# A change to a kernel

A Trainium2 kernel in raw Bass. Each change is traced through the code before it is run; then its result is given, and at the end why.

## The inputs

From the reference program:

~~~python
kernel_name = 'mk_macaron_d2_jaxref_r8_a1f1e8'
~~~

The reference program's inputs, by name, type and shape:

~~~text
L0_attn_x: float32 [4, 1024, 128]
L0_attn_Wq: float32 [128, 128]
L0_attn_Wk: float32 [128, 128]
L0_attn_Wv: float32 [128, 128]
L0_attn_Wo: float32 [128, 128]
L0_ffn_Wr: float32 [128, 4]
L0_ffn_br: float32 [4]
L0_ffn_We1: float32 [4, 128, 512]
L0_ffn_be1: float32 [4, 512]
L0_ffn_We2: float32 [4, 512, 128]
L0_ffn_be2: float32 [4, 128]
L1_attn_Wq: float32 [128, 128]
L1_attn_bq: float32 [128]
L1_attn_Wk: float32 [128, 128]
L1_attn_bk: float32 [128]
L1_attn_Wv: float32 [128, 128]
L1_attn_bv: float32 [128]
L1_attn_Wo: float32 [128, 128]
L1_attn_bo: float32 [128]
L1_attn_beta: float32 [16]
L1_attn_t: float32 [16]
L1_attn_ln_w: float32 [128]
L1_attn_ln_b: float32 [128]
L1_ffn_w_gate: float32 [128, 8]
L1_ffn_w_g: float32 [8, 128, 176]
L1_ffn_w_u: float32 [8, 128, 176]
L1_ffn_w_d: float32 [8, 176, 128]
~~~

## The kernel

This version passes the check below. Parts that the changes do not touch are left out, as marked.

~~~python
from contextlib import ExitStack
import numpy as np
import concourse.bass as bass
from concourse import mybir
F32 = mybir.dt.float32
F16 = mybir.dt.float16
BF16 = mybir.dt.bfloat16
I32 = mybir.dt.int32
ALU = mybir.AluOpType
ACT = mybir.ActivationFunctionType
AX = mybir.AxisListType
P = 128
B, T, D = 4, 1024, 128
H, DH = 16, 8
TOK = B * T
NT = TOK // P
TT = T // P
HEADS = B * H
CH = 512
NCH = TOK // CH
# ... lines 21 to 23 left out
E1, M1 = 8, 176
KT1 = E1 * M1 // P
SPLIT = 3
# ... lines 27 to 30 left out
WSCALE = 64.0
class Chain:
    def __init__(self, eng, sem, base=0):
        self.eng, self.sem, self.n = eng, sem, base
# ... lines 35 to 38 left out
class Mem:
    def __init__(self, nc, ctx, tag):
        self.nc, self.ctx, self.tag, self.sems = nc, ctx, tag, []
    def sb(self, name, shape, dt=F32):
        return self.ctx.enter_context(self.nc.sbuf_tensor(f"{self.tag}_{name}", shape, dt))
    def ps(self, name, shape, dt=F32):
        return self.ctx.enter_context(self.nc.psum_tensor(f"{self.tag}_{name}", shape, dt))
    def sem(self, name):
        self.sems.append(self.ctx.enter_context(self.nc.semaphore(f"{self.tag}_{name}")))
        return self.sems[-1]
# ... lines 49 to 57 left out
def ln_transposed(nc, tag, X, XNT, ident, add_to_x=False, split=None, router=None):
    G = 4
    GT = NT // G
    with ExitStack() as ctx:
# ... lines 62 to 71 left out
        dve_chain, xn_ready, turned, evacuated = (m.sem(x) for x in ("chain", "xnr", "turned", "evac"))
        x_added, high_done, low_done = (m.sem(x) for x in ("xadd", "high", "low"))
        rstd_ready = m.sem("rstdr")
        if router:
            wr, router_in, router_loads, score = router
            psr = m.ps("psr", score.shape)
        routed, scored = m.sem("routed"), m.sem("scored")
        with nc.Block() as block:
            @block.vector
            def _(dve):
                def statistics(g):
                    for k in range(g * GT, (g + 1) * GT):
                        nc.vector.bn_stats(stats[:, k, :], X[:, k, :]).then_inc(stats_done, 1)
# ... lines 85 to 89 left out
                    nc.vector.tensor_scalar(ve[:, tiles], mv[:, tiles, 1], LN_EPS, None, ALU.add).then_inc(ve_ready, 1)
                def normalise(g):
# ... lines 92 to 94 left out
                    link = Chain(dve, dve_chain, 3 * g)
# ... lines 96 to 101 left out
                    for k in range(g * GT, (g + 1) * GT):
                        nc.vector.tensor_scalar(xn[:, k, :], X[:, k, :], mv[:, k, 0:1], rstd[:, k:k + 1],
                                                ALU.subtract, ALU.mult).then_inc(xn_ready, 1)
# ... lines 105 to 111 left out
            def _(pool):
                def low(c):
# ... lines 114 to 116 left out
                    nc.gpsimd.tensor_tensor(XL[:, cols], XNT[:, cols], XH[:, cols], ALU.subtract).then_inc(low_done, 1)
                def add(k):
                    pool.wait_ge(xn_ready, k + 1)
                    nc.gpsimd.tensor_tensor(X[:, k, :], X[:, k, :], xn[:, k, :], ALU.add).then_inc(x_added, 1)
# ... lines 121 to 127 left out
            def _(act):
                nc.scalar.preload_act_table_set("natural_log_exp_and_others")
                def evacuate(c):
                    act.wait_ge(turned, c + 1)
# ... lines 132 to 135 left out
                for g in range(G):
# ... lines 137 to 140 left out
                    nc.scalar.activation(rs[:, tiles], rs[:, tiles], ACT.Exp, scale=-0.5).then_inc(rs_ready, 1)
# ... lines 142 to 146 left out
                if router:
                    act.wait_ge(routed, 1)
                    nc.scalar.activation(score[:], psr[:], ACT.Copy).then_inc(scored, 1)
            @block.tensor
            def _(pe):
                def route(c):
# ... lines 153 to 155 left out
                    if c == NCH - 1:
# ... lines 157 to 159 left out
                for c in range(NCH):
# ... lines 161 to 165 left out
                    last.then_inc(turned, 1)
                    if router and c >= 2:
                        route(c - 2)
                if router:
                    route(NCH - 2)
                    route(NCH - 1)
        m.clear_sems()
def first_argmax(link, nc, onehot, score, top, pref, eq, rank, n):
    link(nc.vector.tensor_reduce(top[:], score[:], AX.X, ALU.max))
    link(nc.vector.tensor_tensor(eq[:], score[:], top[:].unsqueeze(2).broadcast_to([P, NT, n]), ALU.is_equal))
    link(nc.vector.tensor_tensor(pref[:], eq[:], rank[:].unsqueeze(1).broadcast_to([P, NT, n]), ALU.mult))
    link(nc.vector.tensor_reduce(eq[:, :, 0], pref[:], AX.X, ALU.max))
    link(nc.vector.tensor_tensor(onehot[:], pref[:], eq[:, :, 0:1].broadcast_to([P, NT, n]), ALU.is_equal))
def load_ffn0(m, w, sem):
# ... lines 180 to 183 left out
    def load(eng):
        eng.dma_start(wr[:], w["Wr"]).then_inc(sem, 16)
        eng.dma_start(br[:], w["br"].unsqueeze(0).broadcast_to([P, E0])).then_inc(sem, 16)
        eng.dma_start(b1[:], w["be1T"]).then_inc(sem, 16)
        eng.dma_start(b2[:], w["be2"].unsqueeze(0).broadcast_to([P, E0, D])).then_inc(sem, 16)
    return (b1, b2, wr, br), load
FFN0_LOADS = 16 * 4
def load_ffn1(m, w, sem):
    wgate = m.sb("wgate", [P, E1])
# ... lines 193 to 198 left out
def split_weights(nc, tag, pairs, stacks, cleared):
    with ExitStack() as ctx:
# ... lines 201 to 204 left out
        with nc.Block() as block:
            @block.gpsimd
            def _(pool):
                clear_stacks(pool, *stacks, cleared)
# ... lines 209 to 213 left out
            def _(act):
                for n, (_, _, high, _) in enumerate(pairs):
                    act.wait_ge(loaded[n], 16)
                    nc.scalar.activation(high[:], raw[n][:], ACT.Copy, scale=WSCALE).then_inc(high_done, 1)
            @block.vector
            def _(dve):
                for n, (_, _, high, low) in enumerate(pairs):
                    dve.wait_ge(high_done, n + 1)
                    nc.vector.scalar_tensor_tensor(low[:], raw[n][:], WSCALE, high[:], ALU.mult, ALU.subtract)\
                        .then_inc(low_done, 1)
        m.clear_sems()
def s_at(c, e):
    return E0 * c + e if isinstance(c, int) else None
def ffn0(nc, tag, X, split, score, rank, w, parts, weights_in):
    with ExitStack() as ctx:
        m = Mem(nc, ctx, tag)
        top = m.sb("top", [P, NT])
        eq = m.sb("eq", [P, NT, E0])
        pref = m.sb("pref", [P, NT, E0])
# ... lines 233 to 239 left out
        psh = m.ps("psh", [P, 4, CH])
        psy = m.ps("psy", [P, 2, 4, D])
        chain = m.sem("chain")
# ... lines 243 to 246 left out
        with nc.Block() as block:
            @block.gpsimd
            def _(pool):
                def low(s, e):
                    pool.wait_ge(relu_done, FT0 * s + 1)
                    nc.gpsimd.tensor_tensor(hidl[:, e % 2, 0, :], hid[:, 0, :], hidh[:, e % 2, 0, :],
                                            ALU.subtract).then_inc(low_pool, 1)
                for e in range(E0):
                    low(e, e)
                with pool.Fori(1, NCH) as c:
# ... lines 257 to 259 left out
            def _(pe):
                pe.wait_ge(weights_in, FFN0_LOADS)
                def hidden(c, e):
                    for j in range(FT0):
                        if e or not isinstance(c, int):
                            pe.wait_ge(relu_done, FT0 * (E0 * c + e - 1) + j + 1)
                        high, low = (part[:, e, j * P:(j + 1) * P] for part in (w1h, w1l))
                        xh, xl = (part[:, bass.ds(c * CH, CH)] for part in (XH, XL))
# ... lines 268 to 270 left out
                def output(c, e):
# ... lines 272 to 276 left out
                    for q in range(4):
                        for j in range(FT0):
                            high, low = (part[:, e % 2, j, q * P:(q + 1) * P] for part in (hidh, hidl))
# ... lines 280 to 284 left out
                def chunk(c, first):
                    hidden(c, 0)
                    if not first:
# ... lines 288 to 292 left out
                with pe.Fori(1, NCH) as c:
                    chunk(c, False)
                output(NCH - 1, E0 - 1)
            @block.scalar
            def _(act):
                act.wait_ge(weights_in, FFN0_LOADS)
                def relu(c, e, j):
# ... lines 300 to 303 left out
                    if e or not isinstance(c, int):
# ... lines 305 to 309 left out
                    nc.scalar.activation(hidh[:, e % 2, j, :], psh[:, j, :], ACT.Relu, bias=bias,
                                         scale=1.0 / WSCALE)
                    nc.scalar.activation(hid[:, j, :], psh[:, j, :], ACT.Relu, bias=bias,
                                         scale=1.0 / WSCALE).then_inc(relu_done, 1)
# ... lines 314 to 316 left out
                with act.Fori(1, NCH) as c:
# ... lines 318 to 321 left out
            def _(dve):
                dve.wait_ge(weights_in, FFN0_LOADS)
                link = Chain(dve, chain)
                link(nc.vector.tensor_tensor(score[:], score[:], br[:].unsqueeze(1).broadcast_to([P, NT, E0]), ALU.add))
                first_argmax(link, nc, mask, score, top, pref, eq, rank, E0)
                def low(c, e):
                    for j in range(1, FT0):
                        dve.wait_ge(relu_done, FT0 * (E0 * c + e) + j + 1)
                        nc.vector.tensor_tensor(hidl[:, e % 2, j, :], hid[:, j, :], hidh[:, e % 2, j, :], ALU.subtract)\
                            .then_inc(low_done, 1)
                def bias(c, e):
                    for q in range(4):
                        if e:
                            dve.wait_ge(added, 8 * (E0 * c + e - 1) + 4 + q + 1)
                        nc.vector.scalar_tensor_tensor(X[:, 4 * c + q, :], b2[:, e, :], mask[:, 4 * c + q, e:e + 1],
                                                       X[:, 4 * c + q, :], ALU.mult, ALU.add).then_inc(added, 1)
                def add(c, e):
                    dve.wait_ge(y_done, E0 * c + e + 1)
                    for q in range(4):
                        dve.wait_ge(added, 8 * (E0 * c + e) + q + 1)
                        nc.vector.scalar_tensor_tensor(X[:, 4 * c + q, :], psy[:, e % 2, q, :],
                                                       masky[:, 4 * c + q, e:e + 1], X[:, 4 * c + q, :],
                                                       ALU.mult, ALU.add).then_inc(added, 1)
                def chunk(c):
                    for e in range(E0):
                        low(c, e)
                        if e:
                            add(c, e - 1)
                        else:
                            add(c - 1, E0 - 1)
                        bias(c, e)
                low(0, 0)
                link(nc.vector.tensor_scalar(masky[:], mask[:], 0.5 / WSCALE, None, ALU.mult))
                link(nc.vector.tensor_scalar(mask[:], mask[:], 0.5, None, ALU.mult))
                bias(0, 0)
                for e in range(1, E0):
                    low(0, e)
                    add(0, e - 1)
                    bias(0, e)
                with dve.Fori(1, NCH) as c:
                    chunk(c)
                add(NCH - 1, E0 - 1)
        m.clear_sems()
def ffn1(nc, tag, X, spare, split, score, ident, rank, w, parts, weights_in, out=None):
    with ExitStack() as ctx:
# ... lines 367 to 370 left out
        rest = m.sb("rest", [P, NT, E1])
        top = m.sb("top", [P, NT])
        top2 = m.sb("top2", [P, NT])
        eq = m.sb("eq", [P, NT, E1])
        pref = m.sb("pref", [P, NT, E1])
        one1 = m.sb("one1", [P, NT, E1])
        one2 = m.sb("one2", [P, NT, E1])
        pr = m.sb("pr", [P, 4, NT])
        gate = m.sb("gate", [P, NT, E1])
        gate3 = m.sb("gate3", [P, NT, 96], BF16)
        gateT = m.sb("gateT", [96, TOK], BF16)
        identb = m.sb("identb", [P, P], BF16)
        sg = m.sb("sg", [P, 2, CH])
        su = m.sb("su", [P, 2, CH])
        hid = m.sb("hid", [P, 4, CH])
        hidh, hidl = ((m.sb(n, [P, KT1, CH], F16), buf[:, 0:KT1 * CH // 2].bitcast(F16)
                       .rearrange("p (k n) -> p k n", n=CH)) for n, buf in zip(("hidh", "hidl"), spare))
        psg = m.ps("psg", [P, 2, CH])
# ... lines 389 to 399 stand in the diff
            with eng.Fori(1, NCH // 2) as pair:
                for p in range(2):
                    body(2 * pair + p, p)
        def s_min(s):
            return s if isinstance(s, int) else KT1
        def bank(p, k):
            return (KT1 * p + k) % 2
        with nc.Block() as block:
            if out is not None:
                @block.sync
                def _(sp):
                    for c in range(NCH):
                        sp.wait_ge(added, 4 * c + 4)
                        sp.dma_start(out[:, 4 * c:4 * c + 4, :], X[:, 4 * c:4 * c + 4, :]).then_inc(saved, 16)
                    sp.wait_ge(saved, 16 * NCH)
            @block.gpsimd
            def _(pool):
                nc.gpsimd.memset(gate3[:], 0.0).then_inc(cleared, 1)
                def low(c, p, k):
                    s = KT1 * c + k
                    pool.wait_ge(high_done, s + 1)
                    nc.gpsimd.tensor_tensor(hidl[p][:, k, :], hid[:, k % 4, :], hidh[p][:, k, :], ALU.subtract)\
                        .then_inc(low_done, 1)
                def chunk(c, p):
                    for k in range(KT1):
                        low(c, p, k)
                chunks(pool, chunk)
# ... lines 427 to 442 stand in the diff
                    if s_min(s) >= 2:
                        pe.wait_ge(silu_done, s - 1)
                        pe.wait_ge(su_done, s - 1)
                        pe.wait_ge(hid_done, s - 1)
                    xh, xl = (part[:, bass.ds(c * CH, CH)] for part in (XH, XL))
                    for out, highs, lows, done in ((psg, wgh, wgl, g_done), (psu, wuh, wul, u_done)):
                        high, low = (part[:, k * P:(k + 1) * P] for part in (highs, lows))
# ... lines 450 to 455 stand in the diff
                    pe.wait_ge(low_done, KT1 * c + KT1)
                    if not (isinstance(c, int) and c == 0):
                        pe.wait_ge(added, 4 * c)
                    for q in range(4):
                        for k in range(KT1):
                            high, low = (part[p][:, k, q * P:(q + 1) * P] for part in (hidh, hidl))
                            nc.tensor.matmul(psy[:, q, :], high, wdh[:, k, :], start=(k == 0), stop=False)
                            nc.tensor.matmul(psy[:, q, :], high, wdl[:, k, :], start=False, stop=False)
                            last = nc.tensor.matmul(psy[:, q, :], low, wdh[:, k, :], start=False,
                                                    stop=(k == KT1 - 1))
                    last.then_inc(y_done, 1)
# ... lines 467 to 484 stand in the diff
                    act.wait_ge(g_done, s + 1)
                    if s_min(s) >= 2:
                        act.wait_ge(su_done, s - 1)
                    nc.scalar.activation(sg[:, b, :], psg[:, b, :], ACT.Silu, scale=1.0 / WSCALE)\
                        .then_inc(silu_done, 1)
                def high(c, p, k):
                    act.wait_ge(hid_done, KT1 * c + k + 1)
                    if k == 0 and not (isinstance(c, int) and c < 2):
                        act.wait_ge(y_done, c - 1)
                    nc.scalar.activation(hidh[p][:, k, :], hid[:, k % 4, :], ACT.Copy).then_inc(high_done, 1)
# ... lines 495 to 500 stand in the diff
                            high(c - 1, 1 - p, KT1 - 1)
                chunks(act, chunk)
                high(NCH - 1, 1, KT1 - 1)
            @block.vector
# ... lines 505 to 529 stand in the diff
                    dve.wait_ge(silu_done, s + 1)
                    dve.wait_ge(u_done, s + 1)
                    if s_min(s) >= 2:
                        dve.wait_ge(hid_done, s - 1)
                    nc.vector.tensor_tensor(su[:, b, :], psu[:, b, :], sg[:, b, :], ALU.mult)\
                        .then_inc(su_done, 1)
                    dve.wait_ge(m_done, s + 1)
                    dve.wait_ge(su_done, s + 1)
                    if s_min(s) >= 3:
                        dve.wait_ge(low_done, s - 2)
                    nc.vector.tensor_tensor(hid[:, k % 4, :], psm[:, b, :], su[:, b, :], ALU.mult)\
                        .then_inc(hid_done, 1)
                def add(c):
                    dve.wait_ge(y_done, c + 1)
                    for q in range(4):
                        nc.vector.scalar_tensor_tensor(X[:, 4 * c + q, :], psy[:, q, :], 1.0 / WSCALE,
                                                       X[:, 4 * c + q, :], ALU.mult, ALU.add).then_inc(added, 1)
# ... lines 547 to 552 stand in the diff
                add(NCH - 1)
        m.clear_sems()
def load_attention(m, w, sem, biased):
    wqT, wkT, wvT, woT = (m.sb(f"w{n}T{int(biased)}", [P, D]) for n in "qkvo")
    bq, bv, bo, lw, lb = (m.sb(n, [P, 2 if n == "bq" else D]) if biased else None
                          for n in ("bq", "bv", "bo", "lw", "lb"))
    def load(eng):
        for dst, name in ((wqT, "WqT"), (wkT, "WkT"), (wvT, "WvT"), (woT, "WoT")):
            eng.dma_start(dst[:], w[name]).then_inc(sem, 16)
        if biased:
            eng.dma_start(bq[:, 0:1], w["bq"].unsqueeze(1)).then_inc(sem, 16)
            eng.dma_start(bq[:, 1:2], w["bk"].unsqueeze(1)).then_inc(sem, 16)
            for dst, name in ((bv, "bv"), (bo, "bo"), (lw, "ln_w"), (lb, "ln_b")):
                eng.dma_start(dst[:], w[name].unsqueeze(0).broadcast_to([P, D])).then_inc(sem, 16)
    return (wqT, wkT, wvT, bq, bv, woT, bo, lw, lb), load
ATTENTION_LOADS = (16 * 4, 16 * 10)
def project(nc, tag, XNT, V, qd, kd, w, weights_in, biased, ones, paired=False):
    wqT, wkT, wvT, bq, bv = w[:5]
    with ExitStack() as ctx:
        m = Mem(nc, ctx, tag)
        parts = m.sb("parts", [P, 4, SPLIT, CH], BF16)
        rest = m.sb("rest", [P, 4, CH])
        psq = m.ps("psq", [P, 4, CH])
        psv = m.ps("psv", [P, 2, 4, D])
        q_done, hi_done, rest_done, mid_done, lo_done = (m.sem(x) for x in ("qd", "hi", "rest", "mid", "lo"))
# ... lines 578 to 580 left out
        pieces = range(2 * NCH)
        def stores(i):
            return 32 if paired and i % 2 == 0 else 16
        with nc.Block() as block:
            @block.sync
            def _(sp):
                for i in pieces:
                    c, n = divmod(i, 2)
                    b, half = divmod(c, 2)
                    sp.wait_ge(lo_done, i + 1)
                    heads = slice(b * H, (b + 1) * H)
                    if paired and n == 0:
                        for g in range(2):
                            lo = g * CH + half * CH // 2
# ... lines 595 to 597 left out
                    else:
                        sp.dma_start((qd, kd)[n][:, heads, :, half * CH:(half + 1) * CH]
                                     .rearrange("s h d t -> (h d) s t"), parts[:, i % 4]).then_inc(stored[i % 4], 16)
                for r in range(4):
                    sp.wait_ge(stored[r], stores(r) * (2 * NCH // 4))
            @block.tensor
            def _(pe):
                pe.wait_ge(weights_in, loads)
                for c in range(NCH):
# ... lines 607 to 622 left out
            def _(act):
# ... lines 624 to 630 left out
                def middle(i):
                    act.wait_ge(rest_done, i + 1)
                    nc.scalar.activation(parts[:, i % 4, 1, :], rest[:, i % 4, :], ACT.Copy).then_inc(mid_done, 1)
# ... lines 634 to 639 left out
            def _(dve):
                dve.wait_ge(weights_in, loads)
                nc.vector.memset(V[:, :, :, DH:DH + 1], ones).then_inc(ones_set, 1)
                def rest_of(i):
# ... lines 644 to 646 left out
                    nc.vector.scalar_tensor_tensor(rest[:, i % 4, :], psq[:, i % 4, :],
                                                   bq[:, i % 2:i % 2 + 1] if biased else 0.0,
                                                   parts[:, i % 4, 0, :], ALU.add, ALU.subtract).then_inc(rest_done, 1)
                def low(i):
                    dve.wait_ge(mid_done, i + 1)
                    nc.vector.tensor_tensor(parts[:, i % 4, 2, :], rest[:, i % 4, :], parts[:, i % 4, 1, :],
                                            ALU.subtract).then_inc(lo_done, 1)
                def values(c):
                    dve.wait_ge(v_done, c + 1)
                    for q in range(4):
# ... lines 657 to 659 left out
                        if biased:
                            nc.vector.tensor_tensor(out, src, bv[:].rearrange("p (h d) -> p h d", d=DH), ALU.add)\
# ... lines 662 to 664 left out
                for c in range(NCH):
# ... lines 666 to 672 left out
                low(2 * NCH - 1)
                values(NCH - 1)
        m.clear_sems()
def project_out(nc, tag, X, F, ident, w, weights_in, normed):
# ... lines 677 to 679 left out
    with ExitStack() as ctx:
# ... lines 681 to 689 left out
        ptr = m.ps("ptr", [P, 2, CH])
        psy = m.ps("psy", [P, 2, 4, D])
        turned, copied, y_done, added, chain, ve_ready, ln_var, rs_ready = (
            m.sem(x) for x in ("turned", "copied", "yd", "added", "chain", "ve", "lnv", "rsr"))
# ... lines 694 to 696 left out
        with nc.Block() as block:
            @block.tensor
            def _(pe):
                pe.wait_ge(weights_in, loads)
                def turn(c):
# ... lines 702 to 705 left out
                    last.then_inc(turned, 1)
                turn(0)
                for c in range(NCH):
                    if c + 1 < NCH:
# ... lines 710 to 718 left out
            def _(act):
                def copy(c):
                    act.wait_ge(turned, c + 1)
# ... lines 722 to 724 left out
                for c in range(NCH):
                    copy(c)
                for g in range(G if normed else 0):
                    tiles = slice(g * GT, (g + 1) * GT)
# ... lines 729 to 731 left out
                    nc.scalar.activation(rs[:, tiles], rs[:, tiles], ACT.Exp, scale=-0.5).then_inc(rs_ready, 1)
            if normed:
                @block.gpsimd
                def _(pool):
                    pool.wait_ge(weights_in, loads)
                    for g in range(G):
                        tiles = slice(g * GT, (g + 1) * GT)
                        nc.gpsimd.tensor_tensor(X[:, tiles, :], X[:, tiles, :],
                                                lb[:].unsqueeze(1).broadcast_to([P, GT, D]), ALU.add)\
                            .then_inc(lb_added, 1)
                        pool.wait_ge(centred, (g + 1) * GT)
                        nc.gpsimd.tensor_tensor(y[:, tiles, :], y[:, tiles, :],
                                                lw[:].unsqueeze(1).broadcast_to([P, GT, D]), ALU.mult)\
                            .then_inc(weighted, 1)
            @block.vector
            def _(dve):
                dve.wait_ge(weights_in, loads)
                def add(c):
                    dve.wait_ge(y_done, c + 1)
                    tiles = slice(4 * c, 4 * c + 4)
                    if normed:
                        nc.vector.tensor_tensor(y[:, tiles, :], psy[:, c % 2],
                                                bo[:].unsqueeze(1).broadcast_to([P, 4, D]), ALU.add).then_inc(added, 1)
                    else:
                        nc.vector.tensor_tensor(X[:, tiles, :], psy[:, c % 2], X[:, tiles, :], ALU.add)\
                            .then_inc(added, 1)
                def statistics(g):
# ... lines 759 to 764 left out
                    tiles = slice(g * GT, (g + 1) * GT)
                    dve.wait_ge(mv_done, (g + 1) * GT)
                    nc.vector.tensor_scalar(ve[:, tiles], mv[:, tiles, 1], LN_EPS, None, ALU.add).then_inc(ve_ready, 1)
                def centre(g):
                    tiles = slice(g * GT, (g + 1) * GT)
                    dve.wait_ge(ve_ready, g + 1)
                    dve.wait_ge(rs_ready, g + 1)
                    link = Chain(dve, chain, 4 * g)
                    link(nc.vector.tensor_tensor(t1[:, tiles], rs[:, tiles], rs[:, tiles], ALU.mult))
                    link(nc.vector.tensor_tensor(t1[:, tiles], t1[:, tiles], ve[:, tiles], ALU.mult))
                    link(nc.vector.tensor_scalar(t1[:, tiles], t1[:, tiles], -0.5, 1.5, ALU.mult, ALU.add))
                    link(nc.vector.tensor_tensor(rstd[:, tiles], rs[:, tiles], t1[:, tiles], ALU.mult))
                    for k in range(g * GT, (g + 1) * GT):
                        nc.vector.tensor_scalar(y[:, k, :], y[:, k, :], mv[:, k, 0:1], rstd[:, k:k + 1],
                                                ALU.subtract, ALU.mult).then_inc(centred, 1)
                def add_normed(g):
                    tiles = slice(g * GT, (g + 1) * GT)
                    dve.wait_ge(lb_added, g + 1)
                    dve.wait_ge(weighted, g + 1)
                    nc.vector.tensor_tensor(X[:, tiles, :], X[:, tiles, :], y[:, tiles, :], ALU.add)\
                        .then_inc(x_added, 1)
                if not normed:
                    for c in range(NCH):
                        add(c)
# ... lines 789 to 801 left out
def load_stacks(eng, Q, K, qd, kd, g, sem):
    for i in range(SPLIT):
        rows = slice(i * SPLIT * DH, (i + 1) * SPLIT * DH)
        eng.dma_start(Q[rows, :], qd[:, g]).then_inc(sem, 16)
        eng.dma_start(K[rows, :], kd[i, g].unsqueeze(0).broadcast_to([SPLIT, DH, T])).then_inc(sem, 16)
# ... lines 807 to 815 left out
def load_pair_half(eng, Q, K, u, qd, kd, g, sem):
    base = HALF * u
    row = 0
    for i in range(SPLIT):
# ... lines 820 to 822 left out
        eng.dma_start(K[rows, :], kd[i, g].unsqueeze(0).broadcast_to([n, DH, T])).then_inc(sem, 16)
        row += n * DH
HALF = 64
PART_ROWS = DH * SPLIT * (SPLIT + 1) // 2
# ... lines 827 to 829 left out
def attend_causal(nc, tag, V, F, qd, kd, ident, stacks, cleared, masks):
# ... lines 831 to 834 left out
    MAXIMA = [(5, 1), (2, 0), (5, 0), (7, 1), (0, 0), (3, 0), (6, 1), (4, 1), (6, 0), (7, 0), (4, 0), (1, 0)]
    ORDER = [0, 2, 4, 3, 1, 6, 5, 7]
    NP = len(MAXIMA)
    def first(t, g):
        return min(STRIPS, (t + 1 - g) // 2)
# ... lines 840 to 848 left out
    with ExitStack() as ctx:
# ... lines 850 to 865 left out
        max_mm, max_red, joined, rows_turned, rows_sb, chain = (
            m.sem(x) for x in ("maxmm", "maxred", "joined", "rturned", "rsb", "chain"))
# ... lines 868 to 889 left out
        with nc.Block() as block:
# ... lines 891 to 914 left out
            def _(sp):
                sp.wait_ge(cleared, CLEARS)
# ... lines 917 to 948 left out
            def _(pe):
                pe.wait_ge(loaded, 16 * 8)
                def scores_max(s, st, j, y):
                    t, half = MAXIMA[y]
# ... lines 953 to 958 left out
                    for u in range(2):
                        part = slice(HALF * u, HALF * u + PART_ROWS)
                        last = nc.tensor.matmul(of_maximum(y)[:, u, 0:hi - lo], Q[r][part, q:q + P], K[r][part, lo:hi],
                                                start=True, stop=not diagonal)
                    for i in range(2 if diagonal else 0):
                        for u in range(2):
                            part = slice(HALF * u, HALF * (u + 1))
# ... lines 966 to 968 left out
                def scores_tau(s, sm, j, y):
# ... lines 970 to 976 left out
                    for u in range(2):
                        part = slice(HALF * u, HALF * u + PART_ROWS + SPLIT)
# ... lines 979 to 1038 left out
            def _(act):
                def exp_tau(s, y):
# ... lines 1041 to 1044 left out
                    nc.scalar.activation(pt[n % 4][:, :, ga:gb, c * P:CH],
                                         of_weight(y)[:, :, 0:(gb - ga) * width].rearrange("p u (g n) -> p u g n", n=width),
                                         ACT.Exp, scale=SC).then_inc(tau_exp, 1)
# ... lines 1048 to 1061 left out
            def _(dve):
# ... lines 1063 to 1067 left out
                def part(s, it, j, n):
                    top, rem = ptr[0:2 * TT, 0:P], ptr[0:2 * TT, P:2 * P]
                    if n == 0:
# ... lines 1071 to 1074 left out
                        nc.vector.tensor_scalar(rows[:, 0, :], top, -1.0, None, ALU.mult).then_inc(chain, 1)
                    else:
                        dve.wait_ge(chain, 3 * s + n)
                    if n == 1:
                        nc.vector.scalar_tensor_tensor(rem, top, -1.0, rows[:, 0, :], ALU.mult, ALU.subtract)\
                            .then_inc(chain, 1)
                    if n == 2:
                        nc.vector.tensor_copy(rows[:, 1, :], rem).then_inc(chain, 1)
                    if n == 3:
                        nc.vector.tensor_tensor(rows[:, 2, :], rem, rows[:, 1, :], ALU.subtract).then_inc(rows_sb, 1)
# ... lines 1085 to 1100 left out
                def body(it, j):
                    sm, sr, so = at(it, j, 0), at(it, j, 1), at(it, j, LT + 1)
                    for y in range(NP):
                        if y == 0 and sr is not None:
                            join(sr, j - 1)
                        if sm is not None:
                            t, half = MAXIMA[y]
# ... lines 1108 to 1110 left out
                            nc.vector.tensor_reduce(mx[:, j % 2, half, :, strip_at(t)],
                                                    of_maximum(y)[:, :, 0:min(CH, (t + 1) * P - half * CH)],
                                                    AX.X, ALU.max).then_inc(max_red, 1)
# ... lines 1114 to 1121 left out
def attend_both(nc, tag, V, F, par, qd, kd, ident, stacks, cleared):
# ... lines 1123 to 1128 left out
    with ExitStack() as ctx:
# ... lines 1130 to 1149 left out
        max_mm, max_red, rows_turned, rows_sb, chain = (
            m.sem(x) for x in ("maxmm", "maxred", "rturned", "rsb", "chain"))
# ... lines 1152 to 1171 left out
        with nc.Block() as block:
# ... lines 1173 to 1202 left out
            def _(sp):
                sp.wait_ge(cleared, CLEARS)
# ... lines 1205 to 1294 left out
            def _(act):
                nc.scalar.preload_act_table_set("natural_log_exp_and_others")
                def body(it, j):
                    st, se, so = at(it, j, LT), at(it, j, LE), at(it, j, LP + 1)
                    for i in range(2):
# ... lines 1300 to 1311 left out
                        if se is not None:
# ... lines 1313 to 1320 left out
                            else:
                                act.wait_ge(ln_done, se + 1)
                                nc.scalar.activation(buf[:], buf[:], ACT.Exp, scale=-1.0).then_inc(sig_done, 1)
                slots(act, body)
            @block.vector
            def _(dve):
                def negated(it, j):
# ... lines 1328 to 1330 left out
                    top, rem = ptr[0:TT, 0:P], ptr[0:TT, P:2 * P]
# ... lines 1332 to 1334 left out
                    nc.vector.tensor_scalar(rows[:, 0, :], top, -1.0, None, ALU.mult).then_inc(chain, 1)
                    dve.wait_ge(chain, 3 * h + 1)
                    nc.vector.scalar_tensor_tensor(rem, top, -1.0, rows[:, 0, :], ALU.mult, ALU.subtract)\
                        .then_inc(chain, 1)
                    dve.wait_ge(chain, 3 * h + 2)
                    nc.vector.tensor_copy(rows[:, 1, :], rem).then_inc(chain, 1)
                    dve.wait_ge(chain, 3 * h + 3)
                    nc.vector.tensor_tensor(rows[:, 2, :], rem, rows[:, 1, :], ALU.subtract).then_inc(rows_sb, 1)
                def output(it, j, n):
# ... lines 1344 to 1348 left out
                    if n == 0:
# ... lines 1350 to 1352 left out
                        nc.vector.reciprocal(rz[:], o[:, :, :, DH]).then_inc(rz_done, 1)
# ... lines 1354 to 1367 left out
                def body(it, j):
# ... lines 1369 to 1386 left out
                    if ss is not None:
# ... lines 1388 to 1390 left out
                        nc.vector.scalar_tensor_tensor(buf[:, :, CUT:T], buf[:, :, CUT:T],
                                                       parh[:, ((j - LS) // PER) % RING, 0:1], buf[:, :, CUT:T],
                                                       ALU.add, ALU.mult).then_inc(sq_dve, 1)
# ... lines 1394 to 1396 left out
def load_sharpness(nc, tag, par, beta, t):
    with ExitStack() as ctx:
# ... lines 1399 to 1401 left out
        loaded, chain = m.sem("loaded"), m.sem("chain")
        with nc.Block() as block:
            @block.sync
            def _(sp):
                sp.dma_start(bt[:, 0, :], beta.unsqueeze(0).broadcast_to([P, H])).then_inc(loaded, 16)
                sp.dma_start(bt[:, 1, :], t.unsqueeze(0).broadcast_to([P, H])).then_inc(loaded, 16)
            @block.vector
            def _(dve):
                dve.wait_ge(loaded, 32)
                link = Chain(dve, chain)
# ... lines 1412 to 1418 left out
def program(nc, x, out, w, stop=99):
# ... lines 1420 to 1423 left out
    with ExitStack() as ctx:
        m = Mem(nc, ctx, "all")
        X = m.sb("X", [P, NT, D])
# ... lines 1427 to 1433 left out
        loaded, cleared = m.sem("loaded"), m.sem("cleared")
# ... lines 1435 to 1449 left out
        with nc.Block() as block:
            @block.sync
            def _(sp):
                sp.dma_start(X[:], x_v).then_inc(loaded, 16)
                sp.dma_start(ident[:], w["ident"]).then_inc(loaded, 16)
                sp.dma_start(rank0[:], w["rank"][:, E1 - E0:]).then_inc(loaded, 16)
                sp.dma_start(rank1[:], w["rank"]).then_inc(loaded, 16)
# ... lines 1457 to 1462 left out
        def ffn_first(tag):
            with ExitStack() as inner:
                split = [inner.enter_context(nc.sbuf_tensor(f"{tag}_{n}", [P, TOK], F16)) for n in ("XH", "XL")]
                score = inner.enter_context(nc.sbuf_tensor(f"{tag}_score", [P, NT, E0], F32))
                ln_transposed(nc, f"n{tag}", X, XNT, ident, split=split, router=(f0[2], f0_in, FFN0_LOADS, score))
                ffn0(nc, f"f{tag}", X, split, score, rank0, f0, f0_parts, f0_in)
        def ffn_second(tag, out=None):
            with ExitStack() as inner:
                split = [inner.enter_context(nc.sbuf_tensor(f"{tag}_{n}", [P, TOK], F16)) for n in ("XH", "XL")]
                score = inner.enter_context(nc.sbuf_tensor(f"{tag}_score", [P, NT, E1], F32))
# ... lines 1473 to 1492 left out
        for step in (steps[:stop] if isinstance(stop, int) else [steps[i] for i in stop]):
            step()
def kernel(**inputs):
# ... lines 1496 to 1516 left out
    for part in range(SPLIT):
# ... lines 1518 to 1520 left out
    arrays["rank"] = _np.tile(_np.arange(E1, 0, -1, dtype=_np.float32), (P, 1))
# ... lines 1522 to 1533 left out
~~~

## The check

Each version is built for the chip and then run in the instruction-level simulator with its race detector on. The run must end, and the outputs must be finite and agree with the reference within bounds. A version can fail by a data race, a semaphore race, a deadlock, NaN or inf, wrong values, a read of memory that it has not written, or a refusal by the build. The simulator fills memory that was never written with NaN and refuses most reads of bytes that still belong to an earlier tile.

## Change 1, to the kernel above

~~~diff
--- before.py
+++ after.py
@@ -389,11 +389,15 @@
         psu = m.ps("psu", [P, 2, CH])
         psm = m.ps("psm", [P, 2, CH])
         psy = m.ps("psy", [P, 4, D])
-        ident_ready, chain, e2, saved = (m.sem(x) for x in ("identb", "chain", "e2", "saved"))
-        cleared, gate_ready, turned, gate_out = (m.sem(x) for x in ("cleared", "gate", "turned", "gateout"))
+        pst = m.ps("pst", [P, CH])
+        ident_ready, chain, exp_out, saved = (m.sem(x) for x in ("identb", "chain", "expout", "saved"))
+        cleared, turned, gate_out = (m.sem(x) for x in ("cleared", "turned", "gateout"))
         g_done, u_done, m_done, silu_done, su_done, hid_done, high_done, low_done, y_done, added = (
             m.sem(x) for x in ("gd", "ud", "md", "silu", "sud", "hidd", "high", "low", "yd", "added"))
         EARLY = 4
+        PARTS = (slice(0, NT // NCH), slice(NT // NCH, NT))
+        GATE_OPS, GAP_OPS = 24, 12
+        TURNS = {(0, 9): 1, (1, 0): 2, (1, 2): 3, (1, 4): 4, (1, 6): 5, (1, 8): 6, (1, 10): 7}
         def chunks(eng, body):
             for p in range(2):
                 body(p, p)
@@ -427,16 +431,16 @@
             @block.tensor
             def _(pe):
                 pe.wait_ge(weights_in, FFN1_LOADS)
-                pe.wait_ge(gate_ready, 1)
                 pe.wait_ge(ident_ready, 1)
-                for c in range(NCH):
-                    if c >= 2:
-                        pe.wait_ge(gate_out, c - 1)
-                    out = psm[:, c % 2, :].bitcast(BF16)
+                def turn_gates(c):
+                    pe.wait_ge(chain, GATE_OPS if c == 0 else 2 * GATE_OPS)
+                    if c:
+                        pe.wait_ge(gate_out, c)
+                    out = pst[:].bitcast(BF16)
                     for q in range(4):
                         last = nc.tensor.transpose(out[0:96, q * P:(q + 1) * P], gate3[:, 4 * c + q, :], identb[:])
                     last.then_inc(turned, 1)
-                pe.wait_ge(gate_out, NCH)
+                turn_gates(0)
                 def step(c, p, k):
                     b = bank(p, k)
                     s = KT1 * c + k
@@ -450,6 +454,8 @@
                         nc.tensor.matmul(out[:, b, :], high, xh, start=True, stop=False)
                         nc.tensor.matmul(out[:, b, :], high, xl, start=False, stop=False)
                         nc.tensor.matmul(out[:, b, :], low, xh, start=False, stop=True).then_inc(done, 1)
+                    if k == 0:
+                        pe.wait_ge(gate_out, c + 1 if isinstance(c, int) else NCH)
                     nc.tensor.matmul(psm[:, b, :], sel[:, k, :], gateT[:, bass.ds(c * CH, CH)],
                                      start=True, stop=True).then_inc(m_done, 1)
                 def output(c, p):
@@ -467,18 +473,23 @@
                 def chunk(c, p):
                     for k in range(KT1):
                         step(c, p, k)
+                        if isinstance(c, int) and (c, k) in TURNS:
+                            turn_gates(TURNS[c, k])
                         if k == EARLY - 1 and not (isinstance(c, int) and c == 0):
                             output(c - 1, 1 - p)
                 chunks(pe, chunk)
                 output(NCH - 1, 1)
             @block.scalar
             def _(act):
-                act.wait_ge(e2, 1)
-                nc.scalar.activation(pr[:, 1, :], pr[:, 0, :], ACT.Exp).then_inc(e2, 1)
-                for c in range(NCH):
+                def exp_gap(part):
+                    act.wait_ge(chain, part * GATE_OPS + GAP_OPS)
+                    nc.scalar.activation(pr[:, 1, PARTS[part]], pr[:, 0, PARTS[part]], ACT.Exp).then_inc(exp_out, 1)
+                def gates_out(c):
                     act.wait_ge(turned, c + 1)
-                    nc.scalar.activation(gateT[:, c * CH:(c + 1) * CH], psm[:, c % 2, :].bitcast(BF16)[0:96, 0:CH],
+                    nc.scalar.activation(gateT[:, c * CH:(c + 1) * CH], pst[:].bitcast(BF16)[0:96, 0:CH],
                                          ACT.Copy).then_inc(gate_out, 1)
+                exp_gap(0)
+                gates_out(0)
                 def silu(c, p, k):
                     b = bank(p, k)
                     s = KT1 * c + k
@@ -495,6 +506,10 @@
                 def chunk(c, p):
                     for k in range(KT1):
                         silu(c, p, k)
+                        if isinstance(c, int) and (c, k) == (0, 5):
+                            exp_gap(1)
+                        if isinstance(c, int) and (c, k) in TURNS:
+                            gates_out(TURNS[c, k])
                         if k:
                             high(c, p, k - 1)
                         elif not (isinstance(c, int) and c == 0):
@@ -505,25 +520,49 @@
             def _(dve):
                 nc.vector.tensor_copy(identb[:], ident[:]).then_inc(ident_ready, 1)
                 link = Chain(dve, chain)
-                first_argmax(link, nc, one1, score, top, pref, eq, rank, E1)
-                link(nc.vector.scalar_tensor_tensor(rest[:], one1[:], -3.0e38, score[:], ALU.mult, ALU.add))
-                first_argmax(link, nc, one2, rest, top2, pref, eq, rank, E1)
-                nc.vector.tensor_tensor(pr[:, 0, :], top2[:], top[:], ALU.subtract).then_inc(e2, 1)
-                dve.wait_ge(e2, 2)
-                link(nc.vector.tensor_scalar(pr[:, 0, :], pr[:, 1, :], 2.0 * WSCALE, 2.0 * WSCALE, ALU.mult, ALU.add))
-                link(nc.vector.reciprocal(pr[:, 2, :], pr[:, 0, :]))
-                link(nc.vector.tensor_tensor(pr[:, 3, :], pr[:, 2, :], pr[:, 1, :], ALU.mult))
-                link(nc.vector.tensor_tensor(gate[:], one1[:], pr[:, 2, :].unsqueeze(2).broadcast_to([P, NT, E1]),
-                                             ALU.mult))
-                link(nc.vector.tensor_tensor(eq[:], one2[:], pr[:, 3, :].unsqueeze(2).broadcast_to([P, NT, E1]),
-                                             ALU.mult))
-                link(nc.vector.tensor_tensor(gate[:], gate[:], eq[:], ALU.add))
-                dve.wait_ge(cleared, 1)
-                link(nc.vector.tensor_copy(gate3[:, :, 0:E1], gate[:]))
-                link(nc.vector.tensor_tensor(gate[:], gate[:], gate3[:, :, 0:E1], ALU.subtract))
-                link(nc.vector.tensor_copy(gate3[:, :, 32:32 + E1], gate[:]))
-                link(nc.vector.tensor_tensor(gate[:], gate[:], gate3[:, :, 32:32 + E1], ALU.subtract))
-                nc.vector.tensor_copy(gate3[:, :, 64:64 + E1], gate[:]).then_inc(gate_ready, 1)
+                def gates(part, step):
+                    t = PARTS[part]
+                    n = t.stop - t.start
+                    def wide(column):
+                        return column.unsqueeze(2).broadcast_to([P, n, E1])
+                    def first(onehot, source, best, half):
+                        if half == 0:
+                            link(nc.vector.tensor_reduce(best[:, t], source[:, t], AX.X, ALU.max))
+                            link(nc.vector.tensor_tensor(eq[:, t], source[:, t], wide(best[:, t]), ALU.is_equal))
+                            link(nc.vector.tensor_tensor(pref[:, t], eq[:, t],
+                                                         rank[:].unsqueeze(1).broadcast_to([P, n, E1]), ALU.mult))
+                        else:
+                            link(nc.vector.tensor_reduce(eq[:, t, 0], pref[:, t], AX.X, ALU.max))
+                            link(nc.vector.tensor_tensor(onehot[:, t], pref[:, t], wide(eq[:, t, 0]), ALU.is_equal))
+                    if step < 2:
+                        first(one1, score, top, step)
+                    if step == 1:
+                        link(nc.vector.scalar_tensor_tensor(rest[:, t], one1[:, t], -3.0e38, score[:, t],
+                                                            ALU.mult, ALU.add))
+                    if step in (2, 3):
+                        first(one2, rest, top2, step - 2)
+                    if step == 3:
+                        link(nc.vector.tensor_tensor(pr[:, 0, t], top2[:, t], top[:, t], ALU.subtract))
+                    if step == 6:
+                        dve.wait_ge(exp_out, part + 1)
+                        link(nc.vector.tensor_scalar(pr[:, 0, t], pr[:, 1, t], 2.0 * WSCALE, 2.0 * WSCALE,
+                                                     ALU.mult, ALU.add))
+                        link(nc.vector.reciprocal(pr[:, 2, t], pr[:, 0, t]))
+                        link(nc.vector.tensor_tensor(pr[:, 3, t], pr[:, 2, t], pr[:, 1, t], ALU.mult))
+                        link(nc.vector.tensor_tensor(gate[:, t], one1[:, t], wide(pr[:, 2, t]), ALU.mult))
+                    if step == 7:
+                        link(nc.vector.tensor_tensor(eq[:, t], one2[:, t], wide(pr[:, 3, t]), ALU.mult))
+                        link(nc.vector.tensor_tensor(gate[:, t], gate[:, t], eq[:, t], ALU.add))
+                        if part == 0:
+                            dve.wait_ge(cleared, 1)
+                        link(nc.vector.tensor_copy(gate3[:, t, 0:E1], gate[:, t]))
+                        link(nc.vector.tensor_tensor(gate[:, t], gate[:, t], gate3[:, t, 0:E1], ALU.subtract))
+                    if step == 8:
+                        link(nc.vector.tensor_copy(gate3[:, t, 32:32 + E1], gate[:, t]))
+                        link(nc.vector.tensor_tensor(gate[:, t], gate[:, t], gate3[:, t, 32:32 + E1], ALU.subtract))
+                        link(nc.vector.tensor_copy(gate3[:, t, 64:64 + E1], gate[:, t]))
+                for step in range(9):
+                    gates(0, step)
                 def products(c, p, k):
                     b = bank(p, k)
                     s = KT1 * c + k
@@ -547,6 +586,8 @@
                 def chunk(c, p):
                     for k in range(KT1):
                         products(c, p, k)
+                        if isinstance(c, int) and c == 0 and k < 9:
+                            gates(1, k)
                         if k == EARLY - 1 and not (isinstance(c, int) and c == 0):
                             add(c - 1)
                 chunks(dve, chunk)
~~~

### Trace

**Step 1. The diff, hunk by hunk.**
- Hunk 1: adds PSUM tensor `pst` [P, 512] fp32, renames `e2` to `exp_out`, drops `gate_ready`, and adds `PARTS`, `GATE_OPS, GAP_OPS = 24, 12` and `TURNS`.
- Hunk 2 (tensor): the eight-chunk transpose loop becomes `turn_gates(c)`, waiting on `chain` and writing `pst`; only chunk 0 is turned up front.
- Hunk 3 (tensor): at `k == 0` a wait on `gate_out` precedes the `psm` matmul.
- Hunk 4 (tensor and scalar): `turn_gates` is called inside `chunk` at `TURNS`; the scalar preamble becomes `exp_gap(part)` and `gates_out(c)`.
- Hunk 5 (scalar): `exp_gap(1)` at (0, 5) and `gates_out` at `TURNS`.
- Hunk 6 (vector): the gate computation becomes `gates(part, step)` over tile slices, every op through `link`; part 0 runs first.
- Hunk 7 (vector): part 1 is spread over chunk 0, after `products`, for k < 9.

**Step 2. PSUM space and constants.** `psg`, `psu` and `psm` take two 2 KiB banks each, `psy` (4 × 128 fp32) takes one, and `pst` (512 fp32) takes one. The sum within `ffn1` is eight, and the Trainium skill gives eight banks per partition. Any PSUM held by a caller stands in lines left out.
With TOK = 4096, NT = 32, NCH = 8 and KT1 = 8·176/128 = 11, `PARTS` is tiles 0..3 and 4..31, which is chunk 0 and chunks 1..7. That split agrees with `4 * c + q`.

**Step 3. Is the transpose into `pst` legal?** `pst[:].bitcast(BF16)` is 1024 bf16 columns, and four runs of 128 at q·128 use columns 0..511. Each run is of even length, unit step and starts at a multiple of 256 bytes, so it fits one bank and every pair is an aligned word. ScalarE reads `[0:96, 0:CH]`, written by those four transposes. The single buffer is reused under `pe.wait_ge(gate_out, c)`: for c = 1 the value 1 means chunk 0 was copied out. The reuse is ordered.

**Step 4. What does each `link` add to `chain`?** The body of `Chain` that increments is in lines left out. `project_out` fixes its rate: `link = Chain(dve, chain, 4 * g)` is followed by exactly four `link` calls per group, so the base moves by four for four calls. One call is one increment. In the old `ffn1` the gate operations other than the difference and the last `gate3` copy used the same object from base 0.

**Step 5. How many links does part 0 make?** The loop `for step in range(9): gates(0, step)`, counted by hand:
- step 0: `first(one1, score, top, 0)`: reduce, is_equal, mult. 3, total 3.
- step 1: half 1: reduce, is_equal, then the `rest` op. 3, total 6.
- step 2: three ops of half 0. Total 9.
- step 3: two ops of half 1, then `pr[:, 0, t]`. Total 12.
- steps 4 and 5: no branch matches. Total 12.
- step 6: tensor_scalar, reciprocal, `pr[:, 3, t]`, `gate`. 4, total 16.
- step 7: `eq`, `gate` add, copy to `gate3[:, t, 0:E1]`, subtract. 4, total 20.
- step 8: copy to `32:32 + E1`, subtract, copy to `64:64 + E1`. 3, total 23.

So `GAP_OPS = 12` agrees with the count at the end of step 3, while `GATE_OPS = 24` is one above the count at the end of step 8.

**Step 6. Is the missing one supplied elsewhere?** The old text is a cross-check: two `first_argmax` calls give 10, the `rest` op 1, the difference 1, then eleven ops down to the last `gate3` copy. That is 23 as well. The `identb` copy increments `ident_ready`, the memset increments `cleared`, and the exponential increments `exp_out`. No other printed line of `ffn1` increments `chain`. Within the first pass it stands at 23.

**Step 7. Can the first part still progress on the way there?** ScalarE runs `exp_gap(0)`: `act.wait_ge(chain, 0 * 24 + 12)` passes at 12, and its Exp raises `exp_out` to 1. VectorE step 6 waits for `exp_out` 1 and passes. `dve.wait_ge(cleared, 1)` is met by the Pool memset, which waits for nothing. VectorE therefore finishes step 8 with `chain` = 23.

**Step 8. Who makes the 24th increment?** It would be the first link of `gates(1, 0)`, called in `chunk(0, 0)` after `products(0, 0, 0)`. `products` holds `dve.wait_ge(silu_done, s + 1)` and `dve.wait_ge(u_done, s + 1)`, with s = 0, so both must reach 1.
- `u_done` comes only from the TensorE matmuls in `step(0, 0, 0)`.
- `silu_done` comes from ScalarE's `silu(0, 0, 0)`, which waits for `g_done` 1, also from `step(0, 0, 0)`.

TensorE runs `turn_gates(0)` before `chunks(pe, chunk)`. Its first line is `pe.wait_ge(chain, GATE_OPS if c == 0 else 2 * GATE_OPS)`, which is `chain >= 24`. It stops at 23 and never reaches `step`.

ScalarE does not break the ring: after `exp_gap(0)` it stands in `gates_out(0)` at `act.wait_ge(turned, 1)`, and `turned` is raised only by the last transpose of `turn_gates(0)`. Pool, after its memset, waits for `high_done` 1, which hangs on ScalarE. Any sync block waits for `added`. All engines stand still, with TensorE short by one.

**Step 9. The remaining places, briefly.** The second set of counts carries the same offset: `exp_gap(1)` asks for 24 + 12 = 36 where step 3 of part 1 would end at 35, and `turn_gates(1)` asks for 48 where part 1 ends at 46. Step 6 of part 1 would wait for `exp_out` 2 with `chain` at 35, so that is a further block behind the first.

Are the bytes ordered otherwise? The `eq`, `pref` and `gate` slices of the two parts are disjoint and on one engine under `link`. `gateT` columns of chunk c are read only after `gate_out` reaches c + 1, or 8 inside the dynamic loop. `gates_out` calls number 1 + 7 = 8 = NCH, so that wait is consistent with its producers. New vector operands are in SBUF and fp32 except `gate3`, which is bf16 as before. Nothing here comes ahead of the stall.

**Step 10. Weighing.** The stall needs no particular timing: the wait for 24 stands before the only work that lets the 24th increment happen, and 23 is fixed by the code. No output chunk of `ffn1` could be produced before it, so no value fault is met earlier. The unseen part is the body of `Chain`, whose unit rate follows from `Chain(dve, chain, 4 * g)` and from `GAP_OPS` itself matching 12. The forecast is a deadlock at `turn_gates(0)`.

Verdict before the run: it deadlocks (chance of passing: 3 in 100).

### Result

The version deadlocked.

~~~text
DeadlockException: Deadlock detected!
simulate(): machine quiescent with 57 timeline(s) still parked — deadlock:
  core 0 I-10153: parked on SemWait { wait: SyncWait { sync_type: semaphore, id: 248, ant_name: Some("f4_silu"), wait_mode: sem_ge_imm, wait_value: Some(1), wait_reg: None }, receive_overhead_ns: 11 }
  core 0 I-10710: parked on SemWait { wait: SyncWait { sync_type: semaphore, id: 97, ant_name: Some("barrier_Pool_Activation_PE_DVE_SP_release"), wait_mode: sem_ge_imm, wait_value: Some(1), wait_reg: None }, receive_overhead_ns: 0 }
  core 0 I-8533: parked on SemWait { wait: SyncWait { sync_type: semaphore, id: 251, ant_name: Some("f4_high"), wait_mode: sem_ge_imm, wait_value: Some(1), wait_reg: None }, receive_overhead_ns: 35 }
[cut]
~~~

## Trying a fix

Steps 5 and 8 found this fault. `f4_silu` at 1 is the VectorE wait placed in step 8, and `f4_high` at 1 is the Pool wait; the TensorE line is cut. A repair can make `GATE_OPS` the true count, which also corrects step 9's thresholds.

~~~diff
--- before.py
+++ after.py
@@ -397,5 +397,5 @@
         EARLY = 4
         PARTS = (slice(0, NT // NCH), slice(NT // NCH, NT))
-        GATE_OPS, GAP_OPS = 24, 12
+        GATE_OPS, GAP_OPS = 23, 12
         TURNS = {(0, 9): 1, (1, 0): 2, (1, 2): 3, (1, 4): 4, (1, 6): 5, (1, 8): 6, (1, 10): 7}
         def chunks(eng, body):
~~~

With 23, `turn_gates(0)` passes after part 0; the later thresholds become 35 and 46, the ends of steps 3 and 8 of part 1. VectorE reaches 35 after `products(0, 0, 3)` and 46 after `products(0, 0, 8)`, neither of which needs the `exp_gap(1)` or turn that waits for it. The risk is a race between part 1 and chunk 0, but their printed tiles are disjoint, and the transposes are handed over by `turned` and `gate_out`. Chance of passing: 92 in 100.

The patched version passed the check.

The pass confirms that part 0 reaches 23 and that the later waits open. The patch cures the fault and gives up no overlap; it was not run on a chip. One clause of the forecast holds only count by count: `products(0, 0, 8)` needs no turn that waits for 46, but it does need `exp_gap(1)`, since ScalarE issues `silu(0, 0, 8)` after it. That call waits for 35, reached earlier. The printed lines show no other place to mend.

## Why change 1 failed

The rule comes from the code: a wait above the number of increments that can come before it never passes. The Trainium skill's page on debugging hangs names unsatisfiable semaphore waits as a cause, so a chip would hang too; not run there.

The earlier kernel was protected by `gate_ready`, raised by the last `gate3` copy, with no count of links to keep.

The trace in hindsight. The forecast was right. Steps 5 and 8 decided it, and both recount. The second offset in step 9 also recounts, and the patched version is free of it because both later waits derive from the same constant.

Step 4 rested on the left-out body of `Chain`, inferred from `Chain(dve, chain, 4 * g)`. The pass with 23 supports one increment per link. The PSUM space left open in step 2 by unseen callers is settled for the build by the patched version, as are the operand and ordering checks of steps 3 and 9 for the simulator only.

To carry over. When a done-semaphore is replaced by a count on a chain semaphore, count the links by hand against the constant, and check whether the missing increment lies behind the very wait that asks for it.
